# A change to a kernel

A Trainium2 kernel in raw Bass. Each change is traced through the code before it is run; then its result is given, and at the end why.

## The inputs

From the reference program:

~~~python
kernel_name = 'mk_gps_d2_gnn_r8_f0ffe3'
~~~

The reference program's inputs, by name, type and shape:

~~~text
x: float32 [3125, 512]
src: int32 [53125]
dst: int32 [53125]
edge_attr_32: float32 [53125, 32]
edge_attr_4: float32 [53125, 4]
L0_gnn_Wk: float32 [512, 512]
L0_gnn_bk: float32 [512]
L0_gnn_Wq: float32 [512, 512]
L0_gnn_bq: float32 [512]
L0_gnn_Wv: float32 [512, 512]
L0_gnn_bv: float32 [512]
L0_gnn_Wff: float32 [512, 512]
L0_gnn_bff: float32 [512]
L0_mix_qkv_w: float32 [1536, 512]
L0_mix_qkv_b: float32 [1536]
L0_mix_out_w: float32 [512, 512]
L0_mix_out_b: float32 [512]
L0_mix_ln_gamma: float32 [512]
L0_mix_ln_beta: float32 [512]
L0_ffn_Wg: float32 [512, 8]
L0_ffn_bg: float32 [8]
L0_ffn_W1: float32 [8, 512, 256]
L0_ffn_b1: float32 [8, 256]
L0_ffn_W2: float32 [8, 256, 512]
L0_ffn_b2: float32 [8, 512]
L1_gnn_W_pre0: float32 [128, 128]
L1_gnn_b_pre0: float32 [128]
L1_gnn_W_pre1: float32 [128, 128]
L1_gnn_W_nd0: float32 [128, 128]
L1_gnn_b_nd0: float32 [128]
L1_gnn_W_nd1: float32 [128, 128]
L1_gnn_W_g1: float32 [256, 256]
L1_gnn_b_g1: float32 [256]
L1_gnn_W_g2: float32 [256, 256]
L1_gnn_b_g2: float32 [256]
L1_gnn_W_f1: float32 [32, 32]
L1_gnn_W_f2: float32 [32, 512]
L1_gnn_W_s1: float32 [384, 32]
L1_gnn_W_s2: float32 [32, 512]
L1_gnn_W_o0: float32 [128, 128]
L1_gnn_b_o0: float32 [128]
L1_gnn_W_o1: float32 [128, 128]
L1_mix_W_qkv: float32 [1536, 512]
L1_mix_W_proj: float32 [512, 512]
L1_mix_b_proj: float32 [512]
L1_ffn_Wg: float32 [512, 16]
L1_ffn_bg: float32 [16]
L1_ffn_We: float32 [16, 512, 512]
L1_ffn_be: float32 [16, 512]
~~~

## The kernel

This version passes the check below. Parts that the changes do not touch are left out, as marked.

~~~python
from contextlib import ExitStack
import concourse.bass as bass
from concourse import mybir
F32 = mybir.dt.float32
I32 = mybir.dt.int32
I16 = mybir.dt.int16
BF16 = mybir.dt.bfloat16
F16 = mybir.dt.float16
ALU = mybir.AluOpType
ACT = mybir.ActivationFunctionType
AX = mybir.AxisListType.X
RMAX = bass.bass_isa.ReduceOp.max
P = 128
N = 3125
D = 512
NT = -(-N // P)
# ... lines 17 to 19 left out
ET = -(-E // (P * EU)) * EU
EB = ET // EU
EH = EU // 2
U = 5
NB = NT // U
H = 8
# ... lines 26 to 33 left out
NX0 = 8
# ... lines 35 to 57 left out
def need(eng, sem, value):
    if isinstance(value, int) and value <= 0:
        return
    eng.wait_ge(sem, value)
# ... lines 62 to 74 left out
class Stage:
# ... lines 76 to 85 left out
    def sb(self, name, shape, dt=F32):
        return self.ctx.enter_context(self.nc.sbuf_tensor(f"{self.name}_{name}", shape, dt))
    def ps(self, name, shape, dt=F32):
        return self.ctx.enter_context(self.nc.psum_tensor(f"{self.name}_{name}", shape, dt))
# ... lines 90 to 92 left out
class Steps:
    def __init__(self, eng, sem, per_pass):
        self.eng, self.sem, self.per_pass, self.base, self.k = eng, sem, per_pass, 0, 0
    def begin(self, i):
        self.base, self.k = i * self.per_pass, 0
    def did(self, ins):
        self.k += 1
        ins.then_inc(self.sem, 1)
    def wait(self):
        self.eng.wait_ge(self.sem, self.base + self.k)
    def end(self):
        assert self.k == self.per_pass, (self.k, self.per_pass)
def norm_factors(vec, s_step, at, keep, tmp, eps=1e-5):
# ... lines 106 to 132 left out
def sort_keys(vec, s_k, s_key, s_cnt, s_member, sort, keep):
# ... lines 134 to 143 left out
    def first_members():
        mine = slice(0, U)
# ... lines 146 to 148 left out
    def rank(g):
# ... lines 150 to 172 left out
    def place(c):
# ... lines 174 to 204 left out
def front0(nc, io, keep):
    with Stage(nc, "f0") as s:
# ... lines 207 to 212 left out
        xn, xh, xnT, xhT = s.sb("xn", [P, 2, D]), s.sb("xh", [P, 2, D]), s.sb("xnT", [P, 3, D]), s.sb("xhT", [P, 2, D])
# ... lines 214 to 219 left out
        sort.mine, tmp = s.sb("mine", [P, 1]), s.sb("tmp", [P, 2, U])
# ... lines 221 to 226 left out
        s_xn, s_xh, s_tp, s_xT, s_xhT, s_mm, s_rows = (s.sem(n) for n in (
# ... lines 228 to 240 left out
        s_mix, s_y, s_e, s_el, s_v, s_kv, s_q, s_end = (s.sem(n) for n in (
# ... lines 242 to 248 left out
        with nc.Block() as block:
            @block.sync
            def _(sp):
# ... lines 252 to 277 left out
                def tables(i):
                    for j in range(U):
# ... lines 280 to 287 left out
                        for w in range(3):
                            sp.wait_ge(s_rows, 3 * n + w + 1)
                            out, mine = (io["q_rows"], io["kv_rows"], io["kv_rows"])[w][P * n:P * (n + 1), 0:D], rows[:, w, 0:D]
                            if w == 2:
                                out = io["kv_rows"][P * n:P * (n + 1), D:D + ACCW].rearrange("p (k c) -> p k c", k=2)
                                mine = rows[:, 2, :].rearrange("p (k c) -> p k c", k=2)
# ... lines 294 to 339 left out
            def _(vec):
# ... lines 341 to 345 left out
                keys, first_members, rank, totals, bases, place, placed, reached, owners = sort_keys(vec, s_k, s_key, s_cnt0, s_member, sort, keep)
# ... lines 347 to 358 left out
                def first_inverses(i):
# ... lines 360 to 365 left out
                    vec.tensor_tensor(tmp[:, 1, :], tmp[:, 1, :], g.rstd, ALU.mult).then_inc(s_v1, 1)
                    vec.wait_ge(s_v1, at + 3)
                    vec.tensor_scalar(g.rstd2, tmp[:, 1, :], 1e-5, None, ALU.add).then_inc(s_v1, 1)
                def second_inverses(i):
                    g = factors(i)
                    vec.wait_ge(s_r, 2 * i + 2)
                    vec.reciprocal(g.rstd2, g.rstd2).then_inc(s_v1, 1)
                def norms(n):
# ... lines 374 to 377 left out
                    vec.tensor_scalar(xn[:, n % 2, :], keep.X[:, n, :], keep.mean[:, n:n + 1],
                                      keep.rstd[:, n:n + 1], ALU.subtract, ALU.mult).then_inc(s_xn, 1)
                    if n >= SHARED:
                        vec.wait_ge(s_xn, n + 1)
                        vec.wait_ge(s_res, n)
                        vec.tensor_tensor(keep.X[:, n, :], keep.X[:, n, :], xn[:, n % 2, :], ALU.add).then_inc(s_res, 1)
# ... lines 384 to 427 left out
                def tables(i):
                    for j in range(U):
# ... lines 430 to 432 left out
                        for w in range(3):
# ... lines 434 to 439 left out
                            mine, add = rows[:, w, 0:D], (acc[w][:], bias[:, w, :])
                            if w == 2:
                                mine = rows[:, 2, :].rearrange("p (k c) -> p k c", k=2)[:, :, 0:D // 2]
                                add = (x.rearrange("p (k c) -> p k c", k=2) for x in add)
                            vec.tensor_tensor(mine, *add, ALU.add).then_inc(s_rows, 1)
                written_out(NB, tables)
                vec.wait_ge(s_b, 48)
                def mix_sums(b):
# ... lines 448 to 450 left out
                    vec.tensor_tensor(y[:, 0, :].rearrange("p (c n) -> p c n", c=KC),
                                      acc[0][:].rearrange("p (c n) -> p c n", c=KC),
                                      bq[:].unsqueeze(2).broadcast_to([P, KC, P]), ALU.add).then_inc(s_y, 1)
                    vec.wait_ge(s_mix, 3 * b + 2)
                    vec.tensor_tensor(y[:, 1, :], acc[1][:], bkv[:, 0, :], ALU.add).then_inc(s_y, 1)
                def mix_values(b):
                    vec.wait_ge(s_mix, 3 * b + 3)
                    vec.tensor_tensor(v[:, :, 0:P], acc[2][:].rearrange("p (c n) -> p c n", c=KC),
                                      bkv[:, 1, :].rearrange("p (c n) -> p c n", c=KC), ALU.add).then_inc(s_v, 1)
                def mix_elu(b, last):
                    vec.wait_ge(s_e, 4 * b + 2)
                    vec.scalar_tensor_tensor(y[:, 0, :], y[:, 0, :], 0.0, e[:, 0, :], ALU.max, ALU.add).then_inc(s_el, 1)
                    vec.wait_ge(s_e, 4 * b + 4)
# ... lines 464 to 491 left out
            def _(act):
# ... lines 493 to 496 left out
                def twice_normed(n):
                    act.wait_ge(s_xn, n + 1)
                    act.wait_ge(s_v1, NORM * (n // U + 1))
                    need(act, s_tp, 2 * (n - 1))
                    act.activation(xh[:, n % 2, :], xn[:, n % 2, :], ACT.Copy, scale=keep.rstd2[:, n:n + 1]).then_inc(s_xh, 1)
                def members(a):
# ... lines 503 to 507 left out
                    mine = sort.member[:, U * a:U * (a + 1)]
                    act.activation(mine, mine, ACT.Relu, scale=-1.0, bias=1.0).then_inc(s_member, 1)
# ... lines 510 to 515 left out
                def tables(i):
                    for j in range(U):
                        n = U * i + j
                        act.wait_ge(s_tp, 2 * n + 1)
# ... lines 520 to 523 left out
                        act.wait_ge(s_tp, 2 * n + 2)
# ... lines 525 to 540 left out
                def mix(b):
                    for k in range(2):
                        act.wait_ge(s_y, 2 * b + k + 1)
                        need(act, s_el, 2 * (b - 1) + k + 1)
                        act.activation(e[:, k, :], y[:, k, :], ACT.Relu, scale=-1.0).then_inc(s_e, 1)
                        act.wait_ge(s_e, 4 * b + 2 * k + 1)
                        act.activation(e[:, k, :], e[:, k, :], ACT.Exp, scale=-1.0).then_inc(s_e, 1)
# ... lines 548 to 557 left out
            def _(pe):
# ... lines 559 to 561 left out
                def transposes(n):
                    pe.wait_ge(s_xn, n + 1)
# ... lines 564 to 567 left out
                    ins.then_inc(s_tp, 1)
# ... lines 569 to 573 left out
                    ins.then_inc(s_tp, 1)
# ... lines 575 to 628 left out
                def sums(b, last):
                    pe.wait_ge(s_v, b + 1)
# ... lines 631 to 663 left out
def attend0(nc, io, keep):
    with Stage(nc, "s0") as s:
        R, NL, T, VH = 14, 4, 3, H // 2
# ... lines 667 to 684 left out
        s_g = [s.sem(f"gathered{k}") for k in range(R)]
# ... lines 686 to 703 left out
        with nc.Block() as block:
# ... lines 705 to 733 left out
            def _(pool):
                def gather(t):
# ... lines 736 to 739 left out
                    ).then_inc(s_g[t % R], 16)
                def message(t):
                    pool.wait_ge(s_exp, t // 4 + 1)
                    pool.wait_ge(s_g[t % R], 16 * (t // R + 1))
                    rows = half(t, 0)[:, 0:D // 2].rearrange("p (h d) -> p h d", h=VH)
                    pool.tensor_tensor(rows, rows, weights(t, 0).unsqueeze(2).broadcast_to([P, VH, DH]), ALU.mult).then_inc(s_first, 1)
# ... lines 746 to 753 left out
            def _(vec):
                vec.memset(ones1[:], 1.0).then_inc(s_const, 1)
                vec.tensor_scalar(nident, keep.ident[:], -DH ** -0.5, None, ALU.mult).then_inc(s_const, 1)
# ... lines 757 to 760 left out
                def product(t):
                    vec.wait_ge(s_g[t % R], 16 * (t // R + 1))
                    vec.wait_ge(s_mm, t + 1)
                    vec.tensor_tensor(kv[:, t % R, 0:D], pq[t % 2][:], kv[:, t % R, 0:D], ALU.mult).then_inc(s_prod, 1)
                def score(t):
                    vec.wait_ge(s_prod, t + 1)
                    need(vec, s_exp, t // 4 - 3)
                    vec.tensor_reduce(scores(t), by_head(kv[:, t % R, 0:D]), AX, ALU.add).then_inc(s_att, 1)
                def mask(g):
                    vec.wait_ge(s_att, 4 * (g + 1))
                    scores = att[:, g % 4, 0:4 * H].rearrange("p (a h) -> p a h", a=4)
                    vec.tensor_tensor(scores, scores, empty[:, 4 * g:4 * g + 4].unsqueeze(2).broadcast_to([P, 4, H]), ALU.add).then_inc(s_mask, 1)
                def lane_maxima(g):
                    vec.wait_ge(s_mask, g + 1)
                    vec.reduce_max(att[:, (g + 1) % 4, 4 * H:4 * H + 1], att[:, g % 4, :], AX).then_inc(s_col, 1)
                def lowest(g):
                    vec.wait_ge(s_max, g + 1)
                    vec.tensor_reduce(low[:, g % 4:g % 4 + 1], pz[:, 0:P], AX, ALU.min).then_inc(s_low, 1)
# ... lines 779 to 781 left out
                def add(t, node):
# ... lines 783 to 785 left out
                    mine = keep.acc[:, node, :].rearrange("p (k c) -> p k c", k=2)
# ... lines 787 to 819 left out
            def _(act):
# ... lines 821 to 840 left out
                def exps(g):
                    act.wait_ge(s_shift, g + 1)
                    for t in range(4 * g, 4 * g + 4):
                        act.wait_ge(s_g[t % R], 16 * (t // R + 1))
                    first, wrap = 4 * g % R, min(4, R - 4 * g % R)
                    for a, b, at in ((0, wrap, first), (wrap, 4, 0)):
                        if a < b:
                            out = kv[:, at:at + b - a, D:D + ACCW].rearrange("p t (k c) -> p t k c", k=2)[:, :, :, D // 2:HW]
                            mine = att[:, g % 4, H * a:H * b].rearrange("p (t k h) -> p t k h", k=2, h=VH)
                            ins = act.activation(out, mine, ACT.Exp, bias=shift[:, g % 4:g % 4 + 1], scale=DH ** -0.5)
                    ins.then_inc(s_exp, 1)
                    if g > 0:
                        need(act, s_add, 4 * (g - 4) + 1)
                        act.activation(fade[:, g % 4:g % 4 + 1], low[:, (g - 1) % 4:(g - 1) % 4 + 1], ACT.Exp,
                                       bias=low[:, g % 4:g % 4 + 1], scale=-1.0).then_inc(s_fade, 1)
                def message(t):
                    act.wait_ge(s_exp, t // 4 + 1)
                    act.wait_ge(s_g[t % R], 16 * (t // R + 1))
# ... lines 859 to 862 left out
                def soften(i, k):
# ... lines 864 to 870 left out
                    elif k == 2:
                        act.wait_ge(s_soft, 3 * i + 1)
                        act.activation(soft, soft, ACT.Exp, scale=-1.0).then_inc(s_soft, 1)
# ... lines 874 to 897 left out
            def _(pe):
# ... lines 899 to 926 left out
                def sums(t):
# ... lines 928 to 932 left out
                    mine = same[:, t // 4 % T, t % 4, :]
# ... lines 934 to 963 left out
        ins = pe.transpose(bank[:, P * c:P * (c + 1)], kv[:, c, 0:P], ident[:])
# ... lines 965 to 968 left out
        ins = pe.matmul(bank[:, cols], ksum[:, c, :], q[:, cols], start=True, stop=True)
# ... lines 970 to 972 left out
def over_head(x):
    return x.unsqueeze(2).broadcast_to([P, H, DH])
def merge0(nc, io, keep):
    with Stage(nc, "g0") as s:
# ... lines 977 to 988 left out
        with nc.Block() as block:
            @block.sync
            def _(sp):
                def x_back(n):
                    sp.wait_ge(s_agg, n + 1)
                    sp.dma_start(keep.X[:, n, :], io["x1"][P * n:P * (n + 1), :]).then_inc(s_back[n % U], 16)
# ... lines 995 to 1002 left out
            def _(pool):
# ... lines 1004 to 1008 left out
                for n in range(NT):
                    pool.wait_ge(s_back[n % U], 16 * (n // U + 1))
                    pool.tensor_tensor(keep.X[:, n, :], keep.X[:, n, :], extra[:, 0, :], ALU.add).then_inc(s_res, 1)
            @block.vector
            def _(vec):
                st = Steps(vec, s_st, 2)
                def norm_edges(i, j):
                    n = U * i + j
                    st.begin(n)
                    sums = keep.acc[:, n, :].rearrange("p (k c) -> p k c", k=2)
                    den = sums[:, :, D // 2:HW]
                    st.did(vec.scalar_tensor_tensor(z[:, 0, :].rearrange("p (k h) -> p k h", k=2), den, 0.0, den, ALU.is_equal, ALU.add))
                    st.wait()
                    st.did(vec.reciprocal(z[:, 1, :], z[:, 0, :]))
# ... lines 1023 to 1027 left out
                def divide_queries(i, j):
                    n = U * i + j
                    vec.wait_ge(s_zq, n + 1)
                    vec.reciprocal(zq[:, n % 2, :], zq[:, n % 2, :]).then_inc(s_rq, 1)
                    vec.wait_ge(s_rq, n + 1)
                    vec.tensor_tensor(q[:, j, :], q[:, j, :], zq[:, n % 2, :], ALU.mult).then_inc(s_q, 1)
                def add(i, j):
# ... lines 1035 to 1037 left out
                    vec.tensor_tensor(keep.X[:, n, :], keep.X[:, n, :], pout[n % 2][:], ALU.add).then_inc(s_x, 1)
                    vec.wait_ge(s_x, n + 1)
                    vec.bn_stats(keep.stats[:, n, :], keep.X[:, n, :])
# ... lines 1041 to 1081 left out
            def _(pe):
# ... lines 1083 to 1087 left out
                def turn(i, j):
# ... lines 1089 to 1091 left out
                    for c in range(KC):
                        cols = slice(P * c, P * (c + 1))
                        ins = pe.transpose(tpa[n % 2][:, cols], a[:, j, cols], keep.ident[:])
                    ins.then_inc(s_ta, 1)
                turn_kv(pe, keep.kv, keep.ident, pk[1]).then_inc(s_kv, 1)
# ... lines 1097 to 1121 left out
def norm_rows(nc, io, keep, name):
    with Stage(nc, name) as s:
        tmp = s.sb("tmp", [P, 2, NT])
        s_v, s_r = s.sem("steps"), s.sem("roots")
        with nc.Block() as block:
            @block.vector
            def _(vec):
                at = norm_factors(vec, s_v, 0, keep, tmp)
                vec.wait_ge(s_r, 1)
                vec.reciprocal(keep.rstd[:], keep.rstd[:]).then_inc(s_v, 1)
                vec.wait_ge(s_v, at + 1)
            @block.scalar
            def _(act):
                act.wait_ge(s_v, STATS)
                act.activation(keep.rstd[:], keep.rstd[:], ACT.Sqrt).then_inc(s_r, 1)
def gates0(nc, io, keep):
    with Stage(nc, "r0") as s:
        RING = 2 * U
        GW = U * P // 2
        xn = s.sb("xn", [P, RING, D])
        wg, bg, lower8 = s.sb("wg", [P, KC, NX0]), s.sb("bg", [NX0, 1]), s.sb("lower8", [P, NX0 * NX0])
        upper, ones, zero = s.sb("upper", [P, P]), s.sb("ones", [P, P]), s.sb("zero", [P, 1])
        numbers, tokens = s.sb("numbers", [P, P]), s.sb("tokens", [P, NT])
# ... lines 1145 to 1161 stand in the diff
        pc = s.ps("pc", [P, D])
        s_w, s_up, s_xn, s_tp, s_xT, s_l, s_lT, s_g, s_e, s_v = (s.sem(n) for n in (
            "weights", "constants", "normed", "transposed", "xT", "logits", "logitsT", "turned", "exps", "steps"))
# ... lines 1165 to 1170 stand in the diff
                sp.dma_start(wg[:], io["wg0"].rearrange("(c p) n -> p c n", p=P)).then_inc(s_w, 16)
                sp.dma_start(bg[:], io["bg0"][:, :]).then_inc(s_w, 16)
                sp.dma_start(lower8[:], io["lower8"][:, :]).then_inc(s_w, 16)
                sp.dma_start(upper[:], io["upper"][:, :]).then_inc(s_up, 16)
                sp.dma_start(numbers[:], io["numbers"][:, :]).then_inc(s_up, 16)
                sp.dma_start(tokens[:], io["tokens"][:, :]).then_inc(s_up, 16)
                for n in range(NT):
                    sp.wait_ge(s_xn, n + 1)
                    sp.dma_start(io["xn"][P * n:P * (n + 1), :], xn[:, n % RING, :]).then_inc(s_row[n % RING], 16)
                for e in range(NX0):
                    sp.dma_start(keep.w1[:, e], io["w1"][e].rearrange("(c p) n -> p c n", p=P)).then_inc(s_x, 16)
                for e in range(NX0):
                    sp.dma_start(keep.w2[:, e], io["w2"][e].rearrange("(c p) n -> p c n", p=P)).then_inc(s_x, 16)
                sp.dma_start(keep.b1[:].rearrange("p e n -> p (e n)"), io["b1"][0].partition_broadcast(P)).then_inc(s_x, 16)
                sp.dma_start(keep.b2[:].rearrange("p e n -> p (e n)"), io["b2"][0].partition_broadcast(P)).then_inc(s_x, 16)
                for k in range(RING):
                    sp.wait_ge(s_row[k], 16 * len(range(k, NT, RING)))
                sp.wait_ge(s_x, 16 * (2 * NX0 + 2))
            @block.vector
# ... lines 1190 to 1230 stand in the diff
                for k in range(2):
                    at.did(vec.tensor_scalar(pick[:, k], place[:], float(k), None, ALU.is_equal))
                at.wait()
                flat = "p e t -> p (e t)"
                at.did(vec.tensor_tensor_scan(count[:].rearrange(flat), chosen[:].rearrange(flat),
                                              zero[:].broadcast_to([P, NX0 * NT]), 0.0, ALU.add, ALU.add))
                at.did(vec.memset(upto[:, 0:1], 0.0))
                at.wait()
                at.did(vec.tensor_copy(upto[:, 1:NX0 + 1], count[:, :, NT - 1]))
                at.wait()
                vec.tensor_tensor(total[:], upto[:, 1:NX0 + 1], upto[:, 0:NX0], ALU.subtract).then_inc(s_total, 1)
                vec.wait_ge(s_cnt, 1)
                at.did(vec.tensor_scalar(padded[:], pc[:, NX0:2 * NX0], P - 1.0, None, ALU.add))
                at.did(vec.tensor_tensor(base[:], pc[:, 0:NX0], upto[:, 0:NX0], ALU.subtract))
                at.wait()
                at.did(vec.tensor_scalar(padded[:], padded[:], -P, None, ALU.bitwise_and))
                at.wait()
                at.did(vec.tensor_copy(size[:], padded[:]))
                at.wait()
                at.did(vec.tensor_tensor_scan(start[:], size[:], zero[:].broadcast_to([P, NX0]), 0.0, ALU.add, ALU.add))
                at.wait()
                at.did(vec.tensor_tensor(start[:], start[:], size[:], ALU.subtract))
# ... lines 1253 to 1255 left out
                at.did(vec.tensor_tensor(count[:], count[:], base[:].unsqueeze(2).broadcast_to([P, NX0, NT]), ALU.add))
                at.wait()
                by_token = count[:].rearrange("p e t -> p t e")
                for k in range(2):
                    at.did(vec.tensor_tensor(part[:, k], pick[:, k], by_token, ALU.mult))
                at.wait()
                at.did(vec.tensor_reduce(pos[:], part[:], AX, ALU.add))
# ... lines 1263 to 1269 left out
                at.did(vec.tensor_tensor(tile[:], pos[:], row[:], ALU.subtract))
# ... lines 1271 to 1274 left out
                for n in range(NT):
                    for k in range(2):
                        q = 2 * n + k
                        need(vec, s_in, q - RING + 1)
                        vec.tensor_scalar(here[:, q % RING, :], numbers[:], row[:, k, n:n + 1], None, ALU.is_equal)
                        vec.tensor_scalar(mine[:, q % RING, :], numbers[:, 0:XS], tile[:, k, n:n + 1], tokens[:, n:n + 1],
                                          ALU.is_equal, ALU.mult).then_inc(s_hot, 1)
                at.did(vec.tensor_tensor(part[:], pick[:], g[:].unsqueeze(1).broadcast_to([P, 2, NT, NX0]), ALU.mult))
                at.did(vec.tensor_scalar(start[:], start[:], 1.0 / P, None, ALU.mult))
                at.wait()
                vec.tensor_reduce(keep.gates[:], part[:], AX, ALU.add)
                span = [1, XO, NX0]
                at.did(vec.tensor_tensor(reached[:], numbers[0:1, 0:XO].unsqueeze(2).broadcast_to(span),
                                         start[0:1].unsqueeze(1).broadcast_to(span), ALU.is_ge))
                at.wait()
                at.did(vec.tensor_reduce(owner[:], reached[:], AX, ALU.add))
                at.wait()
                at.did(vec.tensor_scalar(keep.expert_of[:], owner[:], -1.0, None, ALU.add))
                vec.wait_ge(s_in, 2 * NT)
                at.did(vec.tensor_copy(keep.token_of[:], pc[:, 2 * NX0:2 * NX0 + XS]))
# ... lines 1295 to 1301 stand in the diff
                        need(act, s_l, 2 * (i - 1))
                        act.activation(xT[:, i % 2, :, P * j:P * (j + 1)], tp[j][:].rearrange("p (c n) -> p c n", c=KC),
                                       ACT.Copy).then_inc(s_xT, 1)
                    for h in range(2):
# ... lines 1306 to 1316 stand in the diff
                        pe.wait_ge(s_xn, n + 1)
                        need(pe, s_xT, n - U + 1)
                        for c in range(KC):
                            cols = slice(P * c, P * (c + 1))
                            ins = pe.transpose(tp[j][:, cols], xn[:, n % RING, cols], keep.ident[:])
                        ins.then_inc(s_tp, 1)
                    pe.wait_ge(s_xT, U * (i + 1))
                    for h in range(2):
                        q = 2 * i + h
                        need(pe, s_lT, q)
                        for c in range(KC):
# ... lines 1328 to 1337 stand in the diff
                pe.matmul(pc[:, 0:NX0], upper[:], total[:], start=True, stop=True)
                pe.matmul(pc[:, NX0:2 * NX0], ones[:], total[:], start=True, stop=True).then_inc(s_cnt, 1)
                for q in range(2 * NT):
                    pe.wait_ge(s_hot, q + 1)
                    pe.matmul(pc[:, 2 * NX0:2 * NX0 + XS], here[:, q % RING, :], mine[:, q % RING, :],
                              start=q == 0, stop=q == 2 * NT - 1).then_inc(s_in, 1)
def expert_regs(nc, engine, keep, n):
    _, four = nc.values_load_multi_w_load_instructions(
        keep.expert_of[0:1, n:n + 4], engines=[engine], min_val=0, max_val=NX0 - 1,
        skip_runtime_bounds_check_because="each owner counts the starts of 8 experts that a tile has reached, less one, and the first starts at 0")
    return four
def experts0(nc, io, keep):
    with Stage(nc, "e0") as s:
        FC = QF // P
        RX, RY = 6, 4
        xrow, xT = s.sb("xrow", [P, RX, D]), s.sb("xT", [P, 2, D])
        pre, hid, hT = (s.sb(n, [P, 2, QF]) for n in ("pre", "hid", "hT"))
        y = s.sb("y", [P, RY, D])
        tp, py = ([s.ps(f"{n}{k}", [P, D]) for k in range(2)] for n in ("tp", "py"))
        ph, tg = ([s.ps(f"{n}{k}", [P, D]) for k in range(2)] for n in ("ph", "tg"))
        zero = s.sb("zero", [P, 2 * D])
        count, lower, spare = s.sb("count", [P, ET]), s.sb("lower", [P, P]), s.sb("spare", [P, 1])
# ... lines 1360 to 1365 left out
        s_tp, s_xT, s_h, s_pre, s_hid, s_tg, s_hT, s_mm, s_y = (s.sem(n) for n in (
            "transposed", "xT", "hidden", "biased", "gelus", "gelusT", "hT", "products", "rows"))
        with nc.Block() as block:
# ... lines 1369 to 1386 left out
            def _(pool):
                pool.memset(zero[:], 0.0).then_inc(s_zero, 1)
                sources = io["src_lines"]
                def lines(b):
                    need(pool, s_cnt, EH * (b - 1))
                    mine = sources[EH * P * b:EH * P * (b + 1)].partition_broadcast(P)
                    pool.dma_start(line[:, b % 2].rearrange("p t n -> p (t n)"), mine).then_inc(s_line[b % 2], 16)
                for n in range(XS):
# ... lines 1395 to 1398 left out
                    need(pool, s_tp, n - RX + 1)
                    pool.indirect_dma_start(
                        xrow[:, n % RX, :], None, io["xn"],
# ... lines 1402 to 1404 left out
            def _(vec):
# ... lines 1406 to 1416 left out
                def counts(b, h):
                    vec.wait_ge(s_line[b % 2], 16 * (b // 2 + 1))
                    for a in range(4):
                        t = EH * b + 4 * h + a
                        need(vec, s_cnt, t - 1)
                        vec.scalar_tensor_tensor(junk[:, a % 2], line[:, b % 2, 4 * h + a, :], keep.src[:, t:t + 1], lower[:],
                                                 ALU.is_equal, ALU.mult, accum_out=count[:, t:t + 1]).then_inc(s_cnt, 1)
                vec.wait_ge(s_low, 32)
                for n in range(XS + 2):
# ... lines 1426 to 1433 left out
                    if n == 2 * EB:
                        vec.wait_ge(s_cnt, ET)
                        lead_rows(vec, s_lead, keep.src, count, spare, go, leads)
            @block.scalar
            def _(act):
                def turned(n):
                    act.wait_ge(s_tp, n + 1)
# ... lines 1441 to 1459 left out
            def _(pe):
                expert = []
                def turn(n):
                    pe.wait_ge(s_x[n % RX], 16 * (n // RX + 1))
                    need(pe, s_xT, n - 1)
                    for c in range(KC):
                        cols = slice(P * c, P * (c + 1))
                        ins = pe.transpose(tp[n % 2][:, cols], xrow[:, n % RX, cols], keep.ident[:])
                    ins.then_inc(s_tp, 1)
# ... lines 1469 to 1477 left out
                def turn_hidden(n):
                    pe.wait_ge(s_hid, n + 1)
                    need(pe, s_hT, n - 1)
                    for f in range(FC):
                        cols = slice(P * f, P * (f + 1))
                        ins = pe.transpose(tg[n % 2][:, cols], hid[:, n % 2, cols], keep.ident[:])
# ... lines 1484 to 1501 left out
def tables1(nc, io, keep):
    with Stage(nc, "t1") as s:
# ... lines 1504 to 1508 left out
        xn = s.sb("xn", [P, U, D])
# ... lines 1510 to 1516 left out
        pg = [s.ps(f"pg{k}", [P, D]) for k in range(4)]
        s_w, s_wab = s.sem("weights"), s.sem("folded")
        s_xn, s_res, s_tp, s_xT, s_p0, s_p0T, s_pr, s_drow = (s.sem(n) for n in (
            "normed", "residual", "transposed", "xT", "scalars", "scalarsT", "projections", "destination_rows"))
        s_sq, s_sum, s_n1, s_g1, s_g1T, s_g2, s_g2T, s_x1, s_nd, s_row = (s.sem(n) for n in (
# ... lines 1522 to 1527 left out
        s_a0, s_a1, s_stats, s_v, s_r = (s.sem(n) for n in (
# ... lines 1529 to 1532 left out
        with nc.Block() as block:
            @block.sync
            def _(sp):
# ... lines 1536 to 1543 left out
                def body(i):
# ... lines 1545 to 1550 left out
                    sp.wait_ge(s_row, U * (i + 1))
# ... lines 1552 to 1571 left out
            def _(vec):
# ... lines 1573 to 1582 left out
                def back_rows(i):
                    for j in range(U + 2):
# ... lines 1585 to 1589 left out
                        if j >= 2:
                            vec.wait_ge(s_a1, n - 1)
                            vec.bn_stats(keep.stats[:, n - 2, :], keep.X[:, n - 2, :]).then_inc(s_stats, 1)
                    vec.wait_ge(s_stats, U * (i + 1))
                    norm_factors(vec, s_v, NORM * i, factors(i), tmp)
                def inverse_roots(i):
                    nodes = slice(U * i, U * (i + 1))
                    vec.wait_ge(s_r, i + 1)
                    vec.reciprocal(keep.rstd[:, nodes], keep.rstd[:, nodes]).then_inc(s_v, 1)
                    vec.wait_ge(s_v, NORM * i + STATS + 1)
                    vec.tensor_scalar(resid[:, 0, nodes], keep.rstd[:, nodes], 1.0, None, ALU.add).then_inc(s_v, 1)
                    vec.scalar_tensor_tensor(resid[:, 1, nodes], keep.mean[:, nodes], -1.0, keep.rstd[:, nodes],
                                             ALU.mult, ALU.mult).then_inc(s_v, 1)
                def normed(i):
                    for j in range(U):
                        n = U * i + j
                        need(vec, s_tp, n - U + 1)
                        vec.tensor_scalar(xn[:, j, :], keep.X[:, n, :], keep.mean[:, n:n + 1], keep.rstd[:, n:n + 1],
                                          ALU.subtract, ALU.mult).then_inc(s_xn, 1)
# ... lines 1609 to 1613 left out
                def node_row(i, j):
# ... lines 1615 to 1618 left out
                    vec.tensor_copy(srow[:, j, P:D], pr[j % 2][:, P:D]).then_inc(s_row, 1)
                back_rows(0)
                inverse_roots(0)
                vec.wait_ge(s_v, NORM)
# ... lines 1623 to 1628 left out
                def body(i):
                    if i + 1 < NB:
                        vec.wait_ge(s_v, NORM * (i + 2))
# ... lines 1632 to 1647 left out
            def _(act):
# ... lines 1649 to 1652 left out
                def roots(i):
                    act.wait_ge(s_v, NORM * i + STATS)
                    act.activation(keep.rstd[:, U * i:U * (i + 1)], keep.rstd[:, U * i:U * (i + 1)], ACT.Sqrt).then_inc(s_r, 1)
                def turned(i):
                    need(act, s_xout, 16 * U * (i - 1))
                    need(act, s_x1, i - 1)
                    for j in range(U):
                        act.wait_ge(s_tp, U * i + j + 1)
# ... lines 1661 to 1669 left out
                def residuals(i):
                    act.wait_ge(s_v, NORM * (i + 1))
                    for j in range(U):
                        n = U * i + j
                        act.wait_ge(s_xn, n + 1)
# ... lines 1675 to 1712 left out
            def _(pe):
                def turns(i):
                    for j in range(U):
                        n = U * i + j
                        pe.wait_ge(s_xn, n + 1)
# ... lines 1718 to 1721 left out
                        ins.then_inc(s_tp, 1)
# ... lines 1723 to 1727 left out
                def hidden(i):
                    need(pe, s_g2T, 4 * i)
                    for k in range(4):
# ... lines 1731 to 1735 left out
                        pe.matmul(pg[k][:, 0:HW], w_g1[:, 1, P * f:P * (f + 1)], n1[:, half], start=False, stop=True).then_inc(s_g1, 1)
# ... lines 1737 to 1746 left out
                def gates(i):
                    pe.wait_ge(s_g1T, 4 * (i + 1))
                    for k in range(4):
# ... lines 1750 to 1752 left out
                        pe.matmul(pg[k][:, 0:HW], w_g2[:, 1, P * f:P * (f + 1)], g1[:, 1, half], start=False, stop=True).then_inc(s_g2, 1)
                def sources(i):
                    pe.wait_ge(s_x1, i + 1)
                    pe.wait_ge(s_drow, U * (i + 1))
                    for j in range(U):
                        n = U * i + j
                        if j >= 2:
                            pe.wait_ge(s_row, n - 1)
# ... lines 1761 to 1776 left out
def edges1(nc, io, keep):
    with Stage(nc, "m1") as s:
        S, R, B = 12, 4, 4
        SD = EH
        GATHER, PAIR = 10, 8
        BW = B * P
# ... lines 1783 to 1809 left out
        s_g = [s.sem(f"gathered{k}") for k in range(S)]
        s_add = [s.sem(f"added{k}") for k in range(R)]
        s_prod, s_ip, s_ipT, s_h, s_soft, s_hid, s_wm, s_wf, s_w2, s_xs, s_st, s_away, s_same, s_msg, s_seg, s_row = (s.sem(n) for n in (
# ... lines 1813 to 1834 left out
        with nc.Block() as block:
            @block.sync
            def _(sp):
                def line_in(g):
                    need(sp, s_same, g - G + 1)
                    mine = io["src_lines"][BW * g:BW * (g + 1)].partition_broadcast(P)
                    sp.dma_start(line[:, g % G].rearrange("p t n -> p (t n)"), mine).then_inc(s_line[g % G], 16)
# ... lines 1842 to 1855 left out
                for g in range(groups + G):
# ... lines 1857 to 1860 left out
                    h, part = g // ahead - 1, g % ahead
# ... lines 1862 to 1874 left out
            def _(pool):
                def gather(b, k):
# ... lines 1877 to 1879 left out
                    for n, row, table in ((0, drow[:, k % SD, :], io["drow"]), (1, srow[:, (EU * b + k) % S, :], io["srow"])):
# ... lines 1881 to 1883 left out
                        ).then_inc(s_g[t % S], 16)
                def scatter(b, k):
                    t = EU * b + k
                    pool.wait_ge(s_row, t + 1)
# ... lines 1888 to 1911 left out
            def _(vec):
# ... lines 1913 to 1922 left out
                def pair(b, k):
                    vec.wait_ge(s_g[(EU * b + k) % S], 32 * ((EU * b + k) // S + 1))
# ... lines 1925 to 1959 left out
                def mixer(b, k):
# ... lines 1961 to 1981 left out
                    if n is not None and j == 4:
                        vec.wait_ge(s_zq, n + 1)
                        need(vec, s_ps, n)
                        vec.reciprocal(z, px[0:H, 0:P]).then_inc(s_rq, 1)
# ... lines 1986 to 1991 left out
                def by_heads():
# ... lines 1993 to 1995 left out
                    for c in range(KC):
                        mine = kvs[:, c, 0:P].rearrange("p (h d) -> p h d", h=2)
# ... lines 1998 to 2006 left out
                def kv_sums(n, part):
                    chunks, width = (slice(0, 3), 3) if part == 0 else (slice(3, KC), 1)
                    vec.wait_ge(s_px, PX * n + 3 + part)
                    vec.wait_ge(s_kvs, 2 * n + part + 1)
# ... lines 2011 to 2030 left out
            def _(act):
# ... lines 2032 to 2041 left out
                def scaled(b, k):
                    t, par = EU * b + k, k % 2
                    act.wait_ge(s_g[(EU * b + k) % S], 32 * ((EU * b + k) // S + 1))
# ... lines 2045 to 2061 left out
                def soften(b, k):
# ... lines 2063 to 2067 left out
                    act.activation(soft[:], soft[:], ACT.Exp, scale=-1.0).then_inc(s_soft, 1)
# ... lines 2069 to 2082 left out
                def rows(b, k):
# ... lines 2084 to 2086 left out
                    act.activation(out[:, k % R, :], pm[:], ACT.Copy).then_inc(s_row, 1)
# ... lines 2088 to 2357 left out
def route1(nc, io, keep):
    with Stage(nc, "r1") as s:
        xn, xT = s.sb("xn", [P, U, D]), s.sb("xT", [P, U, D])
        sums = s.sb("sums", [P, NT, KC])
        wg, bg, order = s.sb("wg", [P, KC, NX1]), s.sb("bg", [P, NX1]), s.sb("order", [P, NX1])
        mean, l, m, pick = s.sb("mean", [P, KC]), s.sb("l", [P, NX1]), s.sb("m", [P, 4]), s.sb("pick", [P, 2, NX1])
        tp = [s.ps(f"tp{k}", [P, D]) for k in range(2)]
        pl = s.ps("pl", [P, NX1])
        s_w, s_f, s_xn, s_tp, s_xT, s_sum, s_mean, s_l, s_st, s_e = (s.sem(n) for n in (
# ... lines 2367 to 2514 left out
def program(nc, io, stop=99):
    with Stage(nc, "keep") as s:
        keep = Kept()
        keep.acc = s.sb("x", [P, NT, ACCW])
        keep.X = keep.acc[:, :, 0:D]
        keep.ident = s.sb("ident", [P, P])
        keep.stats = s.sb("stats", [P, NT, 6])
        keep.mean, keep.rstd, keep.rstd2 = (s.sb(n, [P, NT]) for n in ("mean", "rstd", "rstd2"))
        keep.valid = s.sb("valid", [P, NT])
        keep.src = s.sb("src", [P, ET])
# ... lines 2525 to 2529 left out
        with Stage(nc, "keep0") as s0:
# ... lines 2531 to 2533 left out
            with ExitStack() as early:
                keep.sort.rec = early.enter_context(nc.sbuf_tensor("sort_rec", [P, ET, 2], I32))
                keep.sort.key, keep.sort.idx, keep.sort.hi, keep.sort.lane = (
                    early.enter_context(nc.sbuf_tensor(f"sort_{n}", [P, ET], I32)) for n in ("key", "idx", "hi", "lane"))
                keep.sort.group, keep.sort.pos = (early.enter_context(nc.sbuf_tensor(f"sort_{n}", [P, ET], F32)) for n in ("group", "pos"))
            keep.free = s0.sb("free", [P, ST * H])
            with Stage(nc, "queries") as s1:
                with ExitStack() as early:
                    keep.sort.member, keep.sort.rank = (early.enter_context(nc.sbuf_tensor(f"sort_{n}", [P, NT, ET], F16)) for n in ("member", "rank"))
                    keep.sort.work = early.enter_context(nc.sbuf_tensor("sort_work", [P, NT, SORT_W], F32))
                    keep.sort.tiles, keep.sort.reached = (early.enter_context(nc.sbuf_tensor(f"sort_{n}", [NT, ST], F32)) for n in ("tiles", "reached"))
# ... lines 2545 to 2564 left out
            keep.gate, keep.expert = s4.sb("gate", [P, 1]), s4.sb("expert", [P, 1], I32)
# ... lines 2566 to 2678 left out
~~~

## The check

Each version is built for the chip and then run in the instruction-level simulator with its race detector on. The run must end, and the outputs must be finite and agree with the reference within bounds. A version can fail by a data race, a semaphore race, a deadlock, NaN or inf, wrong values, a read of memory that it has not written, or a refusal by the build. The simulator fills memory that was never written with NaN and refuses most reads of bytes that still belong to an earlier tile. The race detector takes semaphore waits and drains, with what follows from them, as order. Queue order serves between TensorE's matmuls and transposes, except in the row-tile case below; on another engine it does not order a compute instruction's write after an earlier compute instruction's read, whatever the distance. It also counts as data races, when nothing orders them, two engines on one PSUM bank and 32-partition quadrant, reads included; two matmuls from different row tiles of one tiling mode into one bank and quadrant; and two Pool instructions in which different Q7 cores both read or both write the same 16 partitions, the cores being counted from each operand's start partition. A wait on an engine's compute instruction covers its earlier compute instructions. Most reads of SBUF or PSUM bytes last written under another tensor's name are refused, padding included.

## Change 1, to the kernel above

~~~diff
--- before.py
+++ after.py
@@ -1145,17 +1145,18 @@
         lgT = s.sb("lgT", [NX0, NP])
         g = s.sb("g", [P, NT, NX0])
         m = s.sb("m", [P, NT])
-        place, pick, part = s.sb("place", [P, NT, NX0]), s.sb("pick", [P, 2, NT, NX0]), s.sb("part", [P, 2, NT, NX0])
-        chosen, count = s.sb("chosen", [P, NX0, NT]), s.sb("count", [P, NX0, NT])
+        place = s.sb("place", [P, NT, NX0])
         upto, total, base, size, start = (s.sb(n, [P, w]) for n, w in (
             ("upto", NX0 + 1), ("total", NX0), ("base", NX0), ("size", NX0), ("start", NX0)))
         padded, rows = s.sb("padded", [P, NX0], I32), s.sb("rows", [P, 2, NT], I32)
         pos, row, tile = (s.sb(n, [P, 2, NT]) for n in ("pos", "row", "tile"))
         reached, owner = s.sb("reached", [1, XO, NX0]), s.sb("owner", [1, XO])
+        rank, eq = s.sb("rank", [P, U, NX0 * NX0]), s.sb("eq", [P, U, NX0 * NX0])
         with ExitStack() as early:
             xT = early.enter_context(nc.sbuf_tensor("r0_xT", [P, 2, KC, U * P], F32))
-        rank, eq = s.sb("rank", [P, NT, NX0 * NX0]), s.sb("eq", [P, NT, NX0 * NX0])
         here, mine = s.sb("here", [P, RING, P]), s.sb("mine", [P, RING, XS])
+        pick, part = s.sb("pick", [P, 2, NT, NX0]), s.sb("part", [P, 2, NT, NX0])
+        chosen, count = s.sb("chosen", [P, NX0, NT]), s.sb("count", [P, NX0, NT])
         tp = [s.ps(f"tp{k}", [P, D]) for k in range(U)]
         pl = s.ps("pl", [NX0, D])
         pg = s.ps("pg", [P, NT * NX0])
@@ -1165,6 +1166,7 @@
         s_const, s_p, s_total, s_cnt, s_hot, s_in, s_x = (s.sem(n) for n in (
             "ones", "place_steps", "expert_totals", "expert_counts", "one_hots", "tokens_put", "expert_weights"))
         s_row = [s.sem(f"row_out{k}") for k in range(RING)]
+        CHAIN = 10
         with nc.Block() as block:
             @block.sync
             def _(sp):
@@ -1190,41 +1192,49 @@
             def _(vec):
                 vec.memset(ones[:], 1.0).then_inc(s_const, 1)
                 vec.memset(zero[:], 0.0)
-                for n in range(NT):
-                    k = n % RING
-                    need(vec, s_tp, n - RING + 1)
-                    need(vec, s_row[k], 16 * (n // RING))
-                    vec.tensor_scalar(xn[:, k, :], keep.X[:, n, :], keep.mean[:, n:n + 1], keep.rstd[:, n:n + 1],
-                                      ALU.subtract, ALU.mult).then_inc(s_xn, 1)
-                st = Steps(vec, s_v, 0)
-                st.begin(0)
-                def over(x):
-                    return x.unsqueeze(2).broadcast_to([P, NT, NX0])
+                st = Steps(vec, s_v, CHAIN)
+                def normed(i):
+                    for n in range(U * i, U * (i + 1)):
+                        k = n % RING
+                        need(vec, s_tp, n - RING + 1)
+                        need(vec, s_row[k], 16 * (n // RING))
+                        vec.tensor_scalar(xn[:, k, :], keep.X[:, n, :], keep.mean[:, n:n + 1], keep.rstd[:, n:n + 1],
+                                          ALU.subtract, ALU.mult).then_inc(s_xn, 1)
+                def places(i):
+                    mine = slice(U * i, U * (i + 1))
+                    top, gate, wide = m[:, mine], g[:, mine], [P, U, NX0, NX0]
+                    st.begin(i)
+                    vec.wait_ge(s_g, i + 1)
+                    logits = pg[:, NX0 * U * i:NX0 * U * (i + 1)].rearrange("p (t e) -> p t e", e=NX0)
+                    st.did(vec.tensor_reduce(top, logits, AX, ALU.max))
+                    st.wait()
+                    st.did(vec.tensor_tensor(gate, logits, top.unsqueeze(2).broadcast_to([P, U, NX0]), ALU.subtract))
+                    vec.wait_ge(s_e, i + 1)
+                    st.did(vec.tensor_reduce(top, gate, AX, ALU.add))
+                    st.wait()
+                    st.did(vec.reciprocal(top, top))
+                    st.wait()
+                    st.did(vec.tensor_tensor(gate, gate, top.unsqueeze(2).broadcast_to([P, U, NX0]), ALU.mult))
+                    st.wait()
+                    r4, e4 = (x[:].rearrange("p t (a b) -> p t a b", b=NX0) for x in (rank, eq))
+                    this, other = gate.unsqueeze(3).broadcast_to(wide), gate.unsqueeze(2).broadcast_to(wide)
+                    st.did(vec.tensor_tensor(r4, other, this, ALU.is_gt))
+                    st.did(vec.tensor_tensor(e4, other, this, ALU.is_equal))
+                    st.wait()
+                    st.did(vec.tensor_tensor(eq[:], eq[:], lower8[:].unsqueeze(1).broadcast_to([P, U, NX0 * NX0]), ALU.mult))
+                    st.wait()
+                    st.did(vec.tensor_tensor(rank[:], rank[:], eq[:], ALU.add))
+                    st.wait()
+                    st.did(vec.tensor_reduce(place[:, mine], r4, AX, ALU.add))
+                    st.end()
+                normed(0)
+                normed(1)
                 vec.wait_ge(s_w, 48)
-                vec.wait_ge(s_g, 1)
-                logits = pg[:].rearrange("p (t e) -> p t e", e=NX0)
-                st.did(vec.tensor_reduce(m[:], logits, AX, ALU.max))
-                st.wait()
-                st.did(vec.tensor_tensor(g[:], logits, over(m[:]), ALU.subtract))
-                vec.wait_ge(s_e, 1)
-                st.did(vec.tensor_reduce(m[:], g[:], AX, ALU.add))
-                st.wait()
-                st.did(vec.reciprocal(m[:], m[:]))
-                st.wait()
-                st.did(vec.tensor_tensor(g[:], g[:], over(m[:]), ALU.mult))
-                st.wait()
-                wide = [P, NT, NX0, NX0]
-                r4, e4 = (x[:].rearrange("p t (a b) -> p t a b", b=NX0) for x in (rank, eq))
-                this, other = g[:].unsqueeze(3).broadcast_to(wide), g[:].unsqueeze(2).broadcast_to(wide)
-                st.did(vec.tensor_tensor(r4, other, this, ALU.is_gt))
-                st.did(vec.tensor_tensor(e4, other, this, ALU.is_equal))
-                st.wait()
-                st.did(vec.tensor_tensor(eq[:], eq[:], lower8[:].unsqueeze(1).broadcast_to([P, NT, NX0 * NX0]), ALU.mult))
-                st.wait()
-                st.did(vec.tensor_tensor(rank[:], rank[:], eq[:], ALU.add))
-                st.wait()
-                st.did(vec.tensor_reduce(place[:], r4, AX, ALU.add))
-                st.wait()
+                for i in range(NB):
+                    if i + 2 < NB:
+                        normed(i + 2)
+                    places(i)
+                vec.wait_ge(s_v, CHAIN * NB)
                 at = Steps(vec, s_p, 0)
                 at.begin(0)
                 at.did(vec.tensor_scalar(chosen[:], place[:].rearrange("p t e -> p e t"), 2.0, None, ALU.is_lt))
@@ -1295,7 +1305,12 @@
                 at.wait()
             @block.scalar
             def _(act):
+                act.preload_act_table_set("natural_log_exp_and_others")
                 act.wait_ge(s_w, 48)
+                def exps(i):
+                    mine = g[:, U * i:U * (i + 1)]
+                    act.wait_ge(s_v, CHAIN * i + 2)
+                    act.activation(mine, mine, ACT.Exp).then_inc(s_e, 1)
                 for i in range(NB):
                     for j in range(U):
                         act.wait_ge(s_tp, U * i + j + 1)
@@ -1306,11 +1321,19 @@
                         q = 2 * i + h
                         act.wait_ge(s_l, q + 1)
                         act.activation(lgT[:, q * GW:(q + 1) * GW], pl[:, 0:GW], ACT.Identity, bias=bg[:]).then_inc(s_lT, 1)
-                act.wait_ge(s_v, 2)
-                act.activation(g[:], g[:], ACT.Exp).then_inc(s_e, 1)
+                    if i > 0:
+                        exps(i - 1)
+                exps(NB - 1)
             @block.tensor
             def _(pe):
                 pe.wait_ge(s_w, 48)
+                def turned_back(i):
+                    pe.wait_ge(s_lT, 2 * (i + 1))
+                    if i > 0:
+                        pe.wait_ge(s_v, CHAIN * (i - 1) + 2)
+                    for n in range(U * i, U * (i + 1)):
+                        ins = pe.transpose(pg[:, NX0 * n:NX0 * (n + 1)], lgT[:, P * n:P * (n + 1)], keep.ident[0:NX0, 0:NX0])
+                    ins.then_inc(s_g, 1)
                 for i in range(NB):
                     for j in range(U):
                         n = U * i + j
@@ -1328,10 +1351,9 @@
                             ins = pe.matmul(pl[:, 0:GW], wg[:, c, :], xT[:, i % 2, c, GW * h:GW * (h + 1)],
                                             start=c == 0, stop=c == KC - 1)
                         ins.then_inc(s_l, 1)
-                pe.wait_ge(s_lT, 2 * NB)
-                for n in range(NT):
-                    ins = pe.transpose(pg[:, NX0 * n:NX0 * (n + 1)], lgT[:, P * n:P * (n + 1)], keep.ident[0:NX0, 0:NX0])
-                ins.then_inc(s_g, 1)
+                    if i > 0:
+                        turned_back(i - 1)
+                turned_back(NB - 1)
                 pe.wait_ge(s_const, 1)
                 pe.wait_ge(s_up, 48)
                 pe.wait_ge(s_total, 1)
~~~

### Trace

1. The hunks in order.
   - Allocation: `pick`, `part`, `chosen`, `count` move behind `xT`. `rank` and `eq` shrink from `[P, NT, 64]` to `[P, U, 64]` and move ahead of it.
   - `CHAIN = 10` is new.
   - Vector: `normed(i)` and `places(i)` run per batch of U = 5 tiles, with `st = Steps(vec, s_v, CHAIN)` and a final `vec.wait_ge(s_v, CHAIN * NB)`.
   - Scalar: a table preload, and `exps(i)` one batch late.
   - Tensor: `turned_back(i)` one batch late, into the single bank of `pg`, with `s_g` now counting 5.

2. Space. NT = 25, so each of `pick` and `part` takes 1600 B, and each of `chosen` and `count` takes 800 B. Ahead of `xT`, 4800 B leave and 2·1280 = 2560 B arrive. Behind it, 12800 B leave and 4800 B arrive. `xT` itself is 2·4·640·4 = 20480 B as before. Both possible peaks fall, so space is no issue.

3. Which tensors now lie over `xT`, and can they be written while it is live? `here` and `mine` did so before; `pick`, `part`, `chosen` and `count` join them. The earliest write is `chosen`, after `vec.wait_ge(s_v, CHAIN * NB)`. Reaching 50 needs `places(4)`, which waited `s_g` ≥ 5, so `turned_back(4)` is complete. Earlier TensorE work is covered by that wait, including the matmuls that read `xT`. Those matmuls had waited `s_xT` ≥ 25, so ScalarE's writes are ordered too. The bytes are free by then.

4. Are the moved tensors written under their own names before reading? `chosen[:]` is written whole; `count` comes whole from the scan; `pick[:, k]` and `part[:, k]` are written for k = 0 and 1 before use. `rank` and `eq` are written whole by `is_gt` and `is_equal`. No stale read follows.

5. The step count. In `places` the `did` calls are max 1, subtract 2, sum 3, reciprocal 4, multiply 5, `is_gt` 6, `is_equal` 7, `eq` multiply 8, `rank` add 9, reduce into `place` 10. `st.end()` asserts 10 = `CHAIN`. Base is 10i, so increments run 10i+1 to 10i+10. Only VectorE increments `s_v`, so the value 10i+2 has one meaning.

6. Same-engine hazards inside one batch. Subtract reads `top` after `st.wait()` at 10i+1. Sum writes `top` while subtract may still read it? `vec.wait_ge(s_e, i + 1)` stands between, and `exps(i)` ran only after `act.wait_ge(s_v, CHAIN * i + 2)`, so subtract is complete. Reciprocal, multiply and the comparisons each follow a wait. `is_gt` and `is_equal` write different tensors and both are covered by the wait at 10i+7. Steps 8, 9 and 10 are each preceded by a wait.

7. `rank` and `eq` are now reused by every batch. In batch 1, `is_gt` writes `rank`, last read by batch 0's increment 10. The first `st.wait()` of batch 1 waits 11, which requires that increment. Batch 4 likewise waits 41. The reuse is ordered. `m`, `g` and `place` use disjoint slices per batch.

8. PSUM bank of `pg`: 200 fp32, 800 B, touched by TensorE and VectorE.
   - `turned_back(0)` writes columns 0..39 before any read; VectorE waits `s_g` ≥ 1.
   - `turned_back(1)` waits `s_v` ≥ 2, so both reads of batch 0 (increments 1 and 2) are over. VectorE next reads the bank after `s_g` ≥ 2.
   - `turned_back(2)` waits 12, and `turned_back(4)` waits 32, the reads of batch 3.
   
   ScalarE's `exps` reads only `g`, in SBUF. Writes and reads of the bank alternate strictly. The Trainium skill's PSUM page says a first-flag write clears bits rather than data, and transposes packed into one bank with that flag do not accumulate, so columns of earlier batches survive.

9. Could `pc` share that bank if `pg` is not padded? Its first matmul waits `s_total` ≥ 1, which VectorE gives after all `pg` reads, so nothing meets either way. `pl` and `tp` keep their former waits.

10. Logit columns. Batch i fills `lgT` columns 640i to 640i+639 by q = 2i and 2i+1 with GW = 320. `turned_back(i)` reads P·5i onward, the same range, after `s_lT` ≥ 2(i+1). The two agree.

11. Deadlock, first trips. VectorE does `normed(0)` and `normed(1)` (n = 0..9, no positive wait), then `normed(2)`, needing `s_tp` ≥ 5 at n = 14 and `s_row[k]` ≥ 16. TensorE batch 0 gives the first, and the SP loop gives the second from `s_xn` alone once its constant loads are issued. TensorE finishes batch 1 with `s_xn` = 10, `s_xT` = 10 and `s_lT` ≥ 3, all from ScalarE trips 0 and 1 before `exps(0)`. Then `turned_back(0)` sets `s_g` = 1, VectorE reaches `s_v` = 2, and `exps(0)` runs.

12. Middle trip, i = 2. TensorE needs `s_xn` = 15, issued by `normed(2)` before `places(0)`. Its `s_xT` = 15 comes from ScalarE trip 2, which follows `exps(0)`, needing `s_v` ≥ 2 only. `turned_back(1)` needs `s_lT` ≥ 4 and `s_v` ≥ 2. VectorE then passes `normed(3)` (`s_tp` ≥ 10) and `places(1)` with `s_g` = 2. ScalarE reaches `exps(1)` after trip 2, which TensorE already served.

13. Last trips. `normed(4)` needs `s_tp` ≥ 15 and is issued before `places(2)`, so TensorE batch 4 has its 25 rows. `turned_back(3)` waits 22 and `turned_back(4)` waits 32. `places(3)` gets `s_g` = 4 and reaches 32, freeing `turned_back(4)` and `exps(3)`. `places(4)` gets `s_g` = 5 and reaches 42, then `exps(4)` gives `s_e` = 5. No circle forms.

14. Shapes. `gate` is `[P, 5, 8]`; `wide` is `[P, 5, 8, 8]`; `lower8[:]` is `[P, 64]` widened to `[P, 5, 64]`; `r4` reduces to `[P, 5, 8]`, matching `place[:, mine]`. The subtract has one PSUM input. The local `mine` inside `places` and `exps` does not rebind the tensor `mine`.

15. Removed waits and names. The old `st.wait()` before `chosen` is replaced by the wait at 50. The `lower8` load is still covered by `vec.wait_ge(s_w, 48)`. `zero` is read by the scan after that wait at 50, which covers the early memset. Whether left-out lines use `over` or `wide` cannot be told.

16. `act.preload_act_table_set("natural_log_exp_and_others")`. The skill's ScalarE page lists this set with `exp`, and says copy and identity are in every set. `ACT.Copy`, `ACT.Identity` and `ACT.Exp` are therefore all served. The builder's handling of the call itself is not visible.

17. Weighing. No step yields a fault. The riskiest new access is `turned_back(i)` writing the `pg` bank amid VectorE's per-batch reads; `pe.wait_ge(s_v, CHAIN * (i - 1) + 2)` closes it on one side and `vec.wait_ge(s_g, i + 1)` on the other. The arithmetic per tile is unchanged, so values should hold. The remaining doubt is the preload call and unseen lines. The forecast is a pass.

Verdict before the run: it passes the check (chance of passing: 91 in 100).

### Result

The version passed the check.

## Why change 1 passed

A near version failed with a data race:

~~~text
PsumBankConflict: PSUM bank conflict (core 0): PE WRITE(r0_pg) and the earlier DVE READ(r0_pg) both use PSUM bank 6, partitions 0-31, and nothing orders them: the earlier instruction is DVE instruction #2512 and engine PE is only synchronized with DVE instructions through #2502.
Prior Instruction I-31738 : DVE TensorTensor wait:S[r0_steps]>=31 out=[dt.float32@r0_g_set+120:[[200, 128], [1, 40]]] in=[dt.float32@r0_pg_set+120:[[200, 128], [1, 40]], dt.float32@r0_m_set+15:[[25, 128], [1, 5], [0, 8]]] op=AluOpType.subtract  update:S[r0_steps]++1
[cut]
~~~

From that version to this one:

~~~diff
--- before.py
+++ after.py
@@ -1330,4 +1330,6 @@
                 def turned_back(i):
                     pe.wait_ge(s_lT, 2 * (i + 1))
+                    if i > 0:
+                        pe.wait_ge(s_v, CHAIN * (i - 1) + 2)
                     for n in range(U * i, U * (i + 1)):
                         ins = pe.transpose(pg[:, NX0 * n:NX0 * (n + 1)], lgT[:, P * n:P * (n + 1)], keep.ident[0:NX0, 0:NX0])
~~~

The delicate place is the `pg` bank, which TensorE fills batch by batch while VectorE reads earlier batches. `pe.wait_ge(s_v, CHAIN * (i - 1) + 2)` stands before the transposes of `turned_back(i)`. Only the max and the subtract read `logits`, and they are increments 10i+1 and 10i+2, so the wait covers both. `vec.wait_ge(s_g, i + 1)` orders the other side.

The near version lacks that wait. Its message names the DVE subtract that waits for 31, at `r0_pg_set+120`. Since 120 = 8·5·3, this is batch 3, whose increment is 32. The PE write is therefore likely in `turned_back(4)`.

Earlier batches were already ordered indirectly. `turned_back(i)` for i = 1 to 3 follows the matmuls of trip i+1, which waited `s_xT` from a ScalarE trip after `exps(i - 1)`, and that had waited for 10(i-1)+2. `turned_back(4)` has no trip 5. Its `s_lT` ≥ 10 comes after `exps(2)` only, hence `s_v` ≥ 22. This fits "only synchronized with DVE instructions through #2502", ten before #2512.

The deciding rule is one bank and quadrant for two engines, reads included, whatever the columns. It comes from the message and the check, and the skill's PSUM page measures the same on trn2.

The trace in hindsight. The forecast was right. Step 8 decided it, with the wait of 32 for `turned_back(4)`, the one batch where the near run shows the line is needed; step 17 names that line.

Step 11 is false where it says "`s_xn` = 10, `s_xT` = 10 and `s_lT` ≥ 3, all from ScalarE": `s_xn` is raised by VectorE in `normed`, and only `s_xT` and `s_lT` come from ScalarE. The absence of a deadlock still follows, since `normed(0)` and `normed(1)` give the ten.

The pass settles, for the simulator, two open doubts: the builder's handling of the preload call (step 16) and whether left-out lines use `over` or `wide` (step 15). How the near version would run on the chip is not run.

To carry over. When a one-shot PSUM fill is split into batches that share a bank with another engine's reads, check each fill for a wait on the previous batch's last read. Check the last batch separately, because order lent by a following loop trip ends there.
